# A change to a kernel

A Trainium2 kernel in raw Bass. Each change is traced through the code before it is run; then its result is given, and at the end why.

## The inputs

From the reference program:

~~~python
kernel_name = 'mk_gnn_preln_d4_gnn_r8_50d02f'
~~~

The reference program's inputs, by name, type and shape:

~~~text
x: float32 [12500, 32]
src: int32 [200000]
dst: int32 [200000]
edge_attr_3: float32 [200000, 3]
edge_weight: float32 [200000]
L1_gnn_stn1_w: float32 [125, 1, 64]
L1_gnn_stn1_b: float32 [64]
L1_gnn_stn2_w: float32 [125, 64, 64]
L1_gnn_stn2_b: float32 [64]
L1_gnn_stn3_w: float32 [64, 64]
L1_gnn_stn3_b: float32 [64]
L1_gnn_stn4_w: float32 [64, 3]
L1_gnn_stn4_b: float32 [3]
L1_gnn_conv_w: float32 [125, 32, 32]
L1_gnn_conv_b: float32 [32]
L3_gnn_W_gat: float32 [32, 128]
L3_gnn_attn_l: float32 [4, 32]
L3_gnn_attn_r: float32 [4, 32]
L3_gnn_W_ih: float32 [96, 128]
L3_gnn_W_hh: float32 [96, 32]
L3_gnn_b_ih: float32 [96]
L3_gnn_b_hh: float32 [96]
~~~

## The kernel

This version passes the check below. Parts that the changes do not touch are left out, as marked.

~~~python
from contextlib import ExitStack
import concourse.bass as bass
from concourse import mybir
F32 = mybir.dt.float32
I32 = mybir.dt.int32
BF16 = mybir.dt.bfloat16
ALU = mybir.AluOpType
ACT = mybir.ActivationFunctionType
AX = mybir.AxisListType.X
P = 128
N = 12500
E = 200000
D = 32
NB = -(-N // P)
NP = NB * P
L = 1568
SC = 16
SN = L // SC
NBIN = NB + 1
CH = 8
RING = 4
T = 1664
NC = T // CH
NI = NC // RING
ROWS = (NC + 1) * CH * P
WA, WB = 8, 4
PIECE = NC // 8
PT = PIECE * CH
FULL = E // L
# ... lines 30 to 35 stand in the diff
    def __init__(self, nc, name):
        self.nc, self.name, self.stack, self.sems = nc, name, ExitStack(), []
    def sb(self, name, shape, dt=F32):
        return self.stack.enter_context(self.nc.sbuf_tensor(f"{self.name}_{name}", shape, dt))
    def ps(self, name, shape, dt=F32):
        return self.stack.enter_context(self.nc.psum_tensor(f"{self.name}_{name}", shape, dt))
# ... lines 42 to 53 left out
def at(ap, k):
# ... lines 55 to 57 left out
    return ap[bass.ds(k, 1)].rearrange(f"a {' '.join(names)} -> (a {names[0]}) {' '.join(names[1:])}")
def part(tile, k, size):
    return tile[:, bass.ds(k * size, size)]
# ... lines 61 to 69 left out
def constants(nc, k):
    with Phase(nc, "cst") as ph:
        made = ph.sem("made")
        raw = ph.sb("raw", [P, T], I32)
        with nc.Block() as block:
            @block.gpsimd
            def _(pool):
                pool.iota(raw[:, :], pattern=[[1, T]], base=0, channel_multiplier=0).then_inc(made, 1)
                pool.iota(k["part_i"][:, :], pattern=[[0, 1]], base=0, channel_multiplier=1).then_inc(made, 1)
                pool.memset(k["ident"][:, :], 0.0).then_inc(made, 1)
# ... lines 80 to 92 left out
                dve.tensor_copy(k["ident_b"][:, :], k["ident"][:, :])
# ... lines 94 to 107 left out
def layernorm_relu(nc, name, xs, hs, table, width=D):
# ... lines 109 to 142 left out
def sort_edges(nc, name, k, key, fields, rec, W, beside=None):
    with Phase(nc, name) as ph:
        recs = ph.sb("recs", [P, L, W])
        blk = ph.sb("blk", [P, L])
        onehot = ph.sb("onehot", [P, 2, SC, NBIN], BF16)
# ... lines 148 to 154 left out
def count_edges(nc, name, k, key, fields, rec, W, recs, blk, onehot, base, step_blk, hist, rank, total):
    with Phase(nc, name) as ph:
# ... lines 157 to 200 left out
        with nc.Block() as block:
            @block.scalar
            def _(act):
                def body(i):
                    for q in range(2):
                        wait(act, hot[q], i)
                        act.activation(step_blk[:, q], part(blk, i * 2 + q, SC), ACT.Copy).then_inc(taken[q], 1)
# ... lines 208 to 220 left out
            def _(pe):
                def step(i, first, last):
                    for q in range(2):
                        pe.wait_ge(hot[q], i + 1)
                        for j in range(SC):
                            ins = pe.matmul(hist[0:NBIN, 0:1], onehot[:, q, j, :], k["ones_b"][:, 0:1],
                                            start=first and q == 0 and j == 0, stop=last and q == 1 and j == SC - 1,
                                            skip_group_check=True)
                        ins.then_inc(counted[q], 1)
# ... lines 230 to 237 left out
        with nc.Block() as block:
            @block.vector
            def _(dve):
# ... lines 241 to 271 left out
                dve.tensor_scalar(spread[0:NB, :], k["iota"][0:NB, :], small[0:NB, 2:3], None,
                                  ALU.is_ge).then_inc(ended_ready, 1)
# ... lines 274 to 276 left out
            def _(pe):
                pe.wait_ge(tiles_ready, 1)
                pe.matmul(rank[0][0:NBIN, 0:1], k["before"][0:NBIN, 0:NBIN], tiles, start=True,
                          stop=True).then_inc(start_found, 1)
# ... lines 281 to 289 left out
                ins.then_inc(keep_found, 1)
# ... lines 291 to 294 left out
                ins.then_inc(ended_found, 1)
def place_edges(nc, name, k, rec, W, recs, blk, onehot, base, step_blk, hist, rank, total, beside):
    with Phase(nc, name) as ph:
# ... lines 298 to 306 left out
        G = SC // 4
        step_taken, step_filled, step_hot, step_ranked, step_placed, scattered = (
            [ph.sem(f"{n}{q}") for q in range(2)] for n in ("st", "sf", "sh", "sr", "sp", "sc"))
        with nc.Block() as block:
            @block.scalar
            def _(act):
                def body(i):
                    done, gone = snap(act, i + 1), snap(act, i * (16 * SC))
                    for q in range(2):
                        wait(act, step_placed[q], i)
                        act.activation(step_blk[:, q], part(blk, i * 2 + q, SC), ACT.Copy).then_inc(step_taken[q], 1)
                        wait(act, scattered[q], gone)
                        act.activation(step_rec[:, q], part(recs, i * 2 + q, SC), ACT.Copy).then_inc(step_filled[q], 1)
# ... lines 320 to 364 left out
            def _(pe):
                def body(i):
                    done = snap(pe, i + 1)
                    for q in range(2):
# ... lines 369 to 389 left out
                        ins.then_inc(step_ranked[q], 1)
# ... lines 391 to 412 left out
class TablesBeside:
# ... lines 414 to 416 left out
        self.k, self.src, self.K, self.weights, self.tables = k, src, K, weights, tables
        self.plane, self.n = 25 * F, 125 * F // self.PIECE_COLS
    def reserve(self, ph, bank):
        n = self.n
        self.taken = ph.sb("taken", [P, 1, self.K])
        self.turned = ph.sb("turned", [P, P])
        self.product = ph.sb("product", [P, 5 * self.plane])
        self.bank, self.z_ps = bank, [ph.ps(f"z{b}", [P, 512]) for b in range(2)]
        self.copied, self.transposed, self.moved = (ph.sem(n) for n in ("copied", "transposed", "moved"))
        self.made, self.read = ([ph.sem(f"{name}{g}") for g in range(n)] for name in ("made", "read"))
        self.stored = [ph.sem(f"stored{a}") for a in range(5)]
    def take(self, act, pieces, before, after):
        for g in pieces:
# ... lines 430 to 434 left out
            act.activation(self.product[:, o:o + self.PIECE_COLS], self.z_ps[g % 2][:, 0:self.PIECE_COLS],
                           ACT.Copy).then_inc(self.read[g], 1)
    def scalar(self, act, i, q):
        before, after = snap(act, i * 2 + q), snap(act, i * 2 + (q + 1))
        wait(act, self.transposed, before)
        act.activation(self.taken[:, :, :], self.src[:, bass.ds(i * 2 + q, 1), 0:self.K], ACT.Copy).then_inc(self.copied, 1)
# ... lines 441 to 444 left out
        act.activation(self.turned[0:self.K, :], self.bank[0:self.K, 0:P], ACT.Copy).then_inc(self.moved, 1)
# ... lines 446 to 448 left out
    def turn(self, pe, i, q):
        pe.wait_ge(self.copied, snap(pe, i * 2 + (q + 1)))
        wait(pe, self.moved, snap(pe, i * 2 + q))
        pe.nop(nofuse=True)
        pe.transpose(self.bank[0:self.K, 0:P], self.taken[:, 0, :], self.k["ident"][:, :]).then_inc(self.transposed, 1)
    def multiply(self, pe, i, q):
        before, after = snap(pe, i * 2 + q), snap(pe, i * 2 + (q + 1))
# ... lines 456 to 474 left out
R2 = dict(lo=0, keep=8, idx=(16, 24), w=32, words=96)
R3 = dict(lo=0, keep=8, idx=(16,), w=24, words=88)
# ... lines 477 to 493 left out
    dve.tensor_tensor(s["w2"][:, :, :, 1], s["pos"][:, :, :], s["cell"][:, :, :], ALU.subtract)
    dve.drain()
    dve.tensor_scalar(s["w2"][:, :, :, 0], s["w2"][:, :, :, 1], -1.0, 1.0, ALU.mult, ALU.add)
    dve.drain()
    dve.tensor_tensor(s["bc"][:, :, :, :], s["w2"][:, :, 1, :].unsqueeze(3).to_broadcast([P, PT, 2, 2]),
                      s["w2"][:, :, 2, :].unsqueeze(2).to_broadcast([P, PT, 2, 2]), ALU.mult)
    dve.drain()
def prepare_by_source(nc, k, rec, r1, r2):
    with Phase(nc, "pa") as ph:
# ... lines 503 to 506 left out
        odd, even, w_a, t0, t1, t2 = (ph.sb(n, [P, PT]) for n in ("odd", "even", "w_a", "t0", "t1", "t2"))
        ends = ph.sb("ends", [P, PT, 2])
        corners = ph.sb("corners", [P, PT, 2, 4])
# ... lines 510 to 516 left out
        with nc.Block() as block:
# ... lines 518 to 526 left out
            def _(dve):
                def body(i):
                    for q in range(2):
# ... lines 530 to 539 left out
                        w2 = s["w2"][:, :, :, :].rearrange("p t a w -> p (t a) w")
# ... lines 541 to 548 left out
                        ia, ib, ic = (s["cell"][:, :, n] for n in range(3))
# ... lines 550 to 574 left out
                        for o, t, rows in zip(R2["idx"], (t0, t1), (75.0, 50.0)):
                            dve.scalar_tensor_tensor(two[:, q, :, o:o + CH].bitcast(I32), by_chunk(col), rows, by_chunk(t[:, :]),
                                                     ALU.mult, ALU.add)
                        dve.tensor_copy(one[:, q, :, R1["col"]:R1["col"] + CH].bitcast(I32), by_chunk(col))
                        for dst, rr in ((one[:, q], R1), (two[:, q], R2)):
                            dve.tensor_copy(dst[:, :, rr["lo"]:rr["lo"] + CH], by_chunk(lo))
                            dve.tensor_copy(dst[:, :, rr["keep"]:rr["keep"] + CH], by_chunk(part(k["keep"], n, PT)))
# ... lines 582 to 584 left out
            def _(act):
                def body(i):
                    for q in range(2):
                        n = i * 2 + q
                        act.wait_ge(computed[q], i + 1)
                        act.activation(one[:, q, :, R1["hats"]:], knots[:, :, :].rearrange("p (c t) n -> p c (t n)", t=CH * 3), ACT.Copy)
                        act.activation(two[:, q, :, R2["w"]:], corners[:, :, :, :].rearrange("p (c t) a w -> p c (t a w)", t=CH), ACT.Copy)
# ... lines 592 to 595 left out
                looped(act, NC // PIECE // 2, body)
                for q in range(2):
                    act.wait_ge(stored[q], 32 * (NC // PIECE // 2))
def prepare_moved(nc, k, r1, moved, r3):
    with Phase(nc, "pm") as ph:
# ... lines 601 to 608 stand in the diff
        with nc.Block() as block:
            @block.sync
            def _(sp):
                def body(i):
                    for q in range(2):
# ... lines 614 to 619 left out
            def _(dve):
                def body(i):
                    for q in range(2):
                        n = i * 2 + q
                        dve.wait_ge(loaded[q], snap(dve, (i + 1) * 32))
                        if q:
                            dve.wait_ge(packed[0], i + 1)
                        else:
# ... lines 628 to 644 stand in the diff
                looped(dve, NC // PIECE // 2, body)
            @block.scalar
            def _(act):
                def body(i):
                    for q in range(2):
                        n = i * 2 + q
                        act.wait_ge(computed[q], i + 1)
                        act.activation(out[:, q, :, R3["w"]:], corners[:, :, :, :].rearrange("p (c t) a w -> p c (t a w)", t=CH), ACT.Copy)
                        act.drain().then_inc(packed[q], 1)
                        act.wait_ge(packed[q], i + 1)
                        act.dma_start(piece_of(r3, n), out[:, q]).then_inc(stored[q], 16)
# ... lines 656 to 658 left out
def prepare_by_target(nc, k, rec, r4):
    with Phase(nc, "pb") as ph:
        r = ph.sb("r", [P, PT, WB])
        out = ph.sb("out", [P, PIECE, R4["words"]])
        loaded, packed, stored = (ph.sem(n) for n in ("loaded", "packed", "stored"))
        rec3 = rec.rearrange("(c p t) w -> c p (t w)", p=P, t=CH)
# ... lines 665 to 711 left out
def segment_pass(nc, name, k, rec, r, gathers, outs, products, prepare=None, weigh=None, scale=None):
    words, ng = r["words"], len(gathers)
    with Phase(nc, name) as ph:
        recs = ph.sb("recs", [P, RING, words])
        rows = [ph.sb(f"rows{n}", [P, RING, CH, run]) for n, (_, _, run) in enumerate(gathers)]
        onehot = ph.sb("onehot", [P, 2, CH, P])
# ... lines 718 to 723 left out
        with nc.Block() as block:
            @block.sync
            def _(sp):
                def load(c, q, m):
                    wait(sp, chained[q], c(1, m - 1))
                    sp.dma_start(recs[:, q, :], at(rec, chunk(c, q, m))).then_inc(loaded[q], 16)
# ... lines 730 to 780 left out
            def _(pe):
                def multiply(c, q, m):
# ... lines 783 to 786 left out
                    for j in range(CH):
                        for out, operands in enumerate(products([t[:, q, j] for t in rows], q % 2, j, extra)):
                            for a, rhs in enumerate(operands):
                                ins = pe.matmul(sums[out](q % 2, j), onehot[:, q % 2, j, :], rhs,
                                                start=a == 0, stop=a == len(operands) - 1)
                    ins.then_inc(summed[q], 1)
                stages(pe, [(0, multiply)])
            @block.scalar
            def _(act):
                def store(c, q, m):
                    act.wait_ge(chained[q], c(1, m))
                    for t, (w, dram) in zip(carried, outs):
                        act.dma_start(at(dram, chunk(c, q, m)), t[:, q % 2].rearrange("p j w -> p (j w)")).then_inc(stored[q], 16)
# ... lines 800 to 804 left out
def block_sums(nc, name, k, results):
    READ = 28
    LAST_ROW = (NC - 1) * CH * P + CH - 1
    with Phase(nc, name) as ph:
        got = [ph.sem(f"got{n}") for n in range(3)]
        by_row = [bass.AP(dram.tensor, dram.offset, [[w, LAST_ROW + 1], [CH * w, P], [1, w]]) for w, dram, _ in results]
        def read(eng, n):
            with eng.Fori(n * READ, (n + 1) * READ) as b:
                row = eng.value_load(k["last"][0:1, bass.ds(b, 1)], min_val=0, max_val=LAST_ROW)
                for rows, (_, _, tile) in zip(by_row, results):
                    eng.dma_start(tile[:, bass.ds(b, 1), :].rearrange("p b w -> p (b w)"), at(rows, row)).then_inc(got[n], 16)
            eng.wait_ge(got[n], 16 * READ * len(results))
        with nc.Block() as block:
# ... lines 818 to 824 left out
            def _(pool):
                for w, dram, tile in results:
                    rows = dram.rearrange("c p (j w) -> (c p j) w", w=w)
                    for b in range(2 * READ, NB):
                        pool.indirect_dma_start(out=tile[:, b, :], out_offset=None, in_=rows,
# ... lines 830 to 850 stand in the diff
    per = 512 // M
    with Phase(nc, name) as ph:
        taken = ph.sb("taken", [P, 2, G, K])
        turned = ph.sb("turned", [P, 2, G * P])
        t_ps = [[ph.ps(f"t{r}{n}", [P, 512]) for n in range(2)] for r in range(2)]
        o_ps = [[ph.ps(f"o{r}{n}", [P, 512]) for n in range(-(-G // per))] for r in range(2)]
        copied, transposed, moved, multiplied, out_copied = (
            [ph.sem(f"{n}{r}") for r in range(2)] for n in ("copied", "transposed", "moved", "multiplied", "out_copied"))
        with nc.Block() as block:
            @block.scalar
            def _(act):
                def take(r, i):
                    wait(act, transposed[r], i)
                    act.activation(taken[:, r], part(src, i * 2 + r, G)[:, :, 0:K], ACT.Copy).then_inc(copied[r], 1)
                def copy_out(r, i):
                    act.wait_ge(multiplied[r], snap(act, i + 1))
                    for n, o in enumerate(o_ps[r]):
                        g = min(per, G - n * per)
                        act.activation(dst[:, bass.ds((i * 2 + r) * G + n * per, g), :],
                                       o[:, 0:g * M].rearrange("p (g m) -> p g m", m=M), ACT.Copy)
# ... lines 871 to 890 left out
            def _(pe):
                def transpose(r, i):
                    pe.wait_ge(copied[r], snap(pe, i + 1))
                    wait(pe, moved[r], i)
                    pe.nop(nofuse=True)
                    for g in range(G):
                        ins = pe.transpose(t_ps[r][g // 4][0:K, (g % 4) * P:(g % 4 + 1) * P], taken[:, r, g, :], k["ident"][:, :])
                    ins.then_inc(transposed[r], 1)
                def multiply(r, i):
                    pe.wait_ge(moved[r], snap(pe, i + 1))
                    wait(pe, out_copied[r], i)
                    for g in range(G):
                        ins = pe.matmul(o_ps[r][g // per][:, (g % per) * M:(g % per + 1) * M],
                                        turned[0:K, r, g * P:(g + 1) * P], weights, start=True, stop=True)
                    ins.then_inc(multiplied[r], 1)
# ... lines 906 to 916 left out
def turn_blocks(nc, name, k, src, K, blocks, dst):
    with Phase(nc, name) as ph:
        taken = ph.sb("taken", [P, 2, 4, K])
        t_ps = [ph.ps(f"t{r}", [P, 512]) for r in range(2)]
        copied, transposed, moved = ([ph.sem(f"{n}{r}") for r in range(2)] for n in ("copied", "transposed", "moved"))
        with nc.Block() as block:
            @block.scalar
            def _(act):
                def body(i):
                    for r in range(2):
                        wait(act, transposed[r], i)
                        act.activation(taken[:, r], part(src, i * 2 + r, 4), ACT.Copy).then_inc(copied[r], 1)
                looped(act, blocks // 8, body)
            @block.vector
            def _(dve):
                def body(i):
                    done = snap(dve, i + 1)
                    for r in range(2):
                        dve.wait_ge(transposed[r], done)
                        dve.tensor_copy(dst[0:K, bass.ds((i * 2 + r) * (4 * P), 4 * P)], t_ps[r][0:K, :]).then_inc(moved[r], 1)
                looped(dve, blocks // 8, body)
            @block.tensor
            def _(pe):
                def body(i):
                    done = snap(pe, i + 1)
                    for r in range(2):
                        pe.wait_ge(copied[r], done)
                        wait(pe, moved[r], i)
                        pe.nop(nofuse=True)
                        for g in range(4):
                            ins = pe.transpose(t_ps[r][0:K, g * P:(g + 1) * P], taken[:, r, g, :], k["ident"][:, :])
                        ins.then_inc(transposed[r], 1)
                looped(pe, blocks // 8, body)
def elu(nc, name, h, scale=None, bias=None):
    M = h.shape[2]
# ... lines 952 to 977 left out
def load(nc, name, pairs):
    with Phase(nc, name) as ph:
        moved = ph.sem("moved")
        with nc.Block() as block:
            @block.sync
            def _(sp):
                with nc.allow_non_contiguous_dma(reason="small transposed weights"):
                    for dst, src in pairs:
                        sp.dma_start(dst, src).then_inc(moved, 16)
                sp.wait_ge(moved, 16 * len(pairs))
# ... lines 988 to 994 left out
def by_tile(nc, name, k, table, w, spread):
    with Phase(nc, name) as ph:
        rows = ph.sb("rows", [P, T // P, P * w], BF16)
        got, stored = ph.sem("got"), ph.sem("stored")
        blocks = table.rearrange("(b p) w -> b (p w)", p=P)
        with nc.Block() as block:
            @block.gpsimd
            def _(pool):
                for n in range(T // P):
                    pool.indirect_dma_start(out=rows[:, n, :], out_offset=None, in_=blocks,
                                            in_offset=bass.IndirectOffsetOnAxis(ap=k["tile_block"][:, n:n + 1], axis=0)
                                            ).then_inc(got, 16)
            @block.sync
            def _(sp):
                sp.wait_ge(got, 16 * (T // P))
                sp.dma_start(spread.rearrange("(n p) w -> p n w", p=P), rows[:, :, :]).then_inc(stored, 16)
                sp.wait_ge(stored, 16)
def turn_steps(ph, k, recs, lo, loaded, per_load, users_done, onehot, turned, t_ps, hot, transposed, copied):
    def make_hot(dve):
        def step(c, q, m):
# ... lines 1015 to 1017 left out
            for j in range(CH):
                dve.tensor_scalar(onehot[:, q % 2, j, :], k["iota"][:, 0:P], recs[:, q, lo + j:lo + j + 1], None, ALU.is_equal)
            dve.drain().then_inc(hot[q], 1)
        return step
    def transpose(pe):
        def step(c, q, m):
            free, n = two_before(q, m)
# ... lines 1025 to 1031 stand in the diff
        def step(c, q, m):
# ... lines 1033 to 1046 stand in the diff
        raw = ph.sb("raw", [P, RING, CH, WA])
        tabs = ph.sb("tabs", [P, RING, CH, 3 * W], BF16)
# ... lines 1049 to 1057 stand in the diff
        z = [ph.sb(f"z{r}", [P, weights.shape[1]]) for r in range(2)]
        picked, z_stored = ([ph.sem(f"{n}{r}") for r in range(2)] for n in ("picked", "z_stored"))
        z_made, z_read = ([[ph.sem(f"{n}{q}{g}") for g in range(GROUPS)] for q in range(RING)] for n in ("z_made", "z_read"))
        loaded, gathered, hot, transposed, copied, looked, finished, stored = (
            ph.ring(n) for n in ("ld", "ga", "ho", "tr", "co", "lo", "fi", "st"))
        make_hot, transpose, copy = turn_steps(ph, k, recs, R1["lo"], loaded, 48, finished, onehot, turned, t_ps,
                                               hot, transposed, copied)
        rec3 = rec.rearrange("(c p t) w -> c p (t w)", p=P, t=CH)
        spread4 = spread.rearrange("(c t) (n w) -> c n t w", t=CH, w=3 * W)
        with nc.Block() as block:
            @block.sync
            def _(sp):
                def step(c, q, m):
# ... lines 1071 to 1075 left out
                def store_z(c, q, m):
                    if q % 2:
                        sp.wait_ge(z_read[q][GROUPS - 1], c(1, m))
                        sp.dma_start(at(z_table, c.i * 2 + (q // 2 + 2 * (m - 1))), z[q // 2][:, :]).then_inc(z_stored[q // 2], 16)
                stages(sp, [(0, step), (2, store_z)])
# ... lines 1081 to 1083 left out
            def _(pool):
                def step(c, q, m):
# ... lines 1086 to 1096 left out
            def _(dve):
# ... lines 1098 to 1110 left out
                def pick(c, q, m):
                    if q % 2 == 0:
                        wait(dve, z_made[q + 1][GROUPS - 1], c(1, m - 1))
                        dve.tensor_copy(operand[0:K, q // 2, :],
                                        turned_src[0:K, bass.ds((c.i * 2 + q // 2) * P, P)]).then_inc(picked[q // 2], 1)
                stages(dve, [(0, pick), (0, make_hot(dve)), (1, finish)])
            @block.tensor
            def _(pe):
                def look_up(c, q, m):
                    free, n = two_before(q, m)
                    pe.wait_ge(copied[q], c(1, m))
                    pe.wait_ge(loaded[q], c(48, m))
                    wait(pe, finished[free], c(1, n))
                    for j in range(CH):
                        ins = pe.matmul(l_ps[q % 2][:, j * 3 * W:(j + 1) * 3 * W], turned[:, q % 2, j * P:(j + 1) * P], tabs[:, q, j, :],
                                        start=True, stop=True)
                    ins.then_inc(looked[q], 1)
                def multiply(c, q, m):
                    if q % 2 == 0:
                        pe.wait_ge(picked[q // 2], c(1, m))
                    for g in range(GROUPS):
                        if g >= 2:
                            pe.wait_ge(z_read[q][g - 2], c(1, m))
# ... lines 1134 to 1140 stand in the diff
            def _(act):
                def store(c, q, m):
                    act.wait_ge(finished[q], c(1, m))
                    act.dma_start(at(moved, chunk(c, q, m)), out[:, q % 2].rearrange("p t w -> p (t w)")).then_inc(stored[q], 16)
                def take(c, q, m):
                    if q % 2 == 0:
                        wait(act, z_stored[q // 2], c(16, m - 1))
# ... lines 1148 to 1154 stand in the diff
def max_pass(nc, k, r4, table, kept_rows, maxima):
    W = D + 4
    HALF = CH // 2
    with Phase(nc, "mx") as ph:
        recs = ph.sb("recs", [P, RING, R4["words"]])
        rows = ph.sb("rows", [P, RING, CH, W])
# ... lines 1161 to 1164 left out
        banks = [ph.ps(f"s{n}", [P, 512]) for n in range(CH)]
# ... lines 1166 to 1169 left out
        with nc.Block() as block:
            @block.sync
            def _(sp):
                def step(c, q, m):
                    wait(sp, chained[q], c(1, m - 1))
                    sp.dma_start(recs[:, q, :], at(r4, chunk(c, q, m))).then_inc(loaded[q], 16)
                def keep_rows(c, q, m):
                    sp.wait_ge(gathered[q], c(16 * CH, m))
                    sp.dma_start(at(kept_rows, chunk(c, q, m)), rows[:, q].rearrange("p j w -> p (j w)")).then_inc(rows_stored[q], 16)
                stages(sp, [(0, step), (2, keep_rows)])
# ... lines 1180 to 1182 left out
            def _(pool):
                def step(c, q, m):
# ... lines 1185 to 1195 left out
            def _(dve):
# ... lines 1197 to 1206 left out
                def chain(c, q, m):
                    free, n = two_before(q, m)
                    dve.tensor_scalar(drop[:, :], recs[:, q, R4["keep"]:R4["keep"] + CH], -1.0, NEG, ALU.add, ALU.mult)
                    for h in range(2):
                        dve.wait_ge(scored[q][h], c(1, m))
                        for j in range(HALF * h, HALF * (h + 1)):
                            ins = dve.tensor_reduce(tile_max[:, j, :], banks[j][:, :].rearrange("p (h e) -> p h e", e=P), axis=AX, op=ALU.max)
                        ins.then_inc(reduced[q][h], 1)
# ... lines 1215 to 1224 left out
            def _(pe):
                def score(c, q, m):
# ... lines 1227 to 1229 left out
                    for h in range(2):
                        wait(pe, reduced[free][h], c(1, n))
                        for j in range(HALF * h, HALF * (h + 1)):
                            pe.matmul(banks[j][:, :], other[:, q % 2, j, :], k["ident_b"][:, :].unsqueeze(1).to_broadcast([P, 4, P]),
                                      start=True, stop=False, skip_group_check=True)
                            for head in range(4):
                                ins = pe.matmul(banks[j][:, head * P:(head + 1) * P],
                                                rows[:, q, j, D + head:D + head + 1].to_broadcast([P, P]), k["ident"][:, :],
                                                start=False, stop=head == 3, skip_group_check=True)
                        ins.then_inc(scored[q][h], 1)
# ... lines 1240 to 1248 left out
def attention_pass(nc, k, r4, kept_rows, spread, result):
    W, OUT = 8, 4 * D + 4
    with Phase(nc, "at") as ph:
        recs = ph.sb("recs", [P, RING, R4["words"]])
        rows = ph.sb("rows", [P, RING, CH, D + 4])
        tabs = ph.sb("tabs", [P, RING, CH, 3 * W], BF16)
        own = ph.sb("own", [P, CH, W])
        onehot = ph.sb("onehot", [P, RING, CH, P])
        turned = ph.sb("turned", [P, 2, CH * P], BF16)
# ... lines 1258 to 1260 left out
        t_ps = [ph.ps(f"t{b}", [P, 512]) for b in range(2)]
        s_ps = [[ph.ps(f"s{r}{b}", [P, 512]) for b in range(3)] for r in range(2)]
        l_ps = [s[2][:, 512 - CH * 3 * W:512] for s in s_ps]
        loaded, hot, transposed, copied, looked, scored, powered, built, summed, chained, stored = (
# ... lines 1265 to 1268 left out
        with nc.Block() as block:
            @block.sync
            def _(sp):
                def step(c, q, m):
# ... lines 1273 to 1275 left out
                    sp.dma_start(rows[:, q].rearrange("p j w -> p (j w)"), at(kept_rows, n)).then_inc(loaded[q], 16)
# ... lines 1277 to 1290 left out
            def _(dve):
# ... lines 1292 to 1305 left out
                def weigh(c, q, m):
# ... lines 1307 to 1325 left out
            def _(pe):
                def transpose(c, q, m):
                    before, n = one_before(q, m)
                    pe.wait_ge(hot[q], c(1, m))
                    wait(pe, copied[before], c(1, n))
                    for j in range(CH):
                        ins = pe.transpose(t_ps[j // 4][:, (j % 4) * P:(j % 4 + 1) * P], onehot[:, q, j, :], k["ident"][:, :])
                    ins.then_inc(transposed[q], 1)
                def look_up(c, q, m):
                    free, n = two_before(q, m)
                    pe.wait_ge(copied[q], c(1, m))
                    wait(pe, chained[free], c(1, n))
                    for j in range(CH):
                        ins = pe.matmul(l_ps[q % 2][:, j * 3 * W:(j + 1) * 3 * W], turned[:, q % 2, j * P:(j + 1) * P], tabs[:, q, j, :],
                                        start=True, stop=True)
                    ins.then_inc(looked[q], 1)
                def multiply(c, q, m):
# ... lines 1343 to 1345 left out
                    for j in range(CH):
                        ins = pe.matmul(s_ps[q % 2][j // 3][:, (j % 3) * OUT:(j % 3 + 1) * OUT], onehot[:, q, j, :],
                                        weighted[:, q % 2, j, :], start=True, stop=True)
                    ins.then_inc(summed[q], 1)
                stages(pe, [(2, multiply), (1, look_up), (0, transpose)])
            @block.scalar
            def _(act):
                def copy(c, q, m):
# ... lines 1354 to 1356 left out
                    for b in range(2):
                        act.activation(turned[:, q % 2, b * 4 * P:(b + 1) * 4 * P], t_ps[b][:, :], ACT.Copy)
                    act.drain().then_inc(copied[q], 1)
# ... lines 1360 to 1370 left out
def spline_gnn(nc, x, src, dst, edge_attr, edge_weight, stn1_w, stn1_b, stn2_w, stn2_b, stn3_w, stn3_b, stn4_w, stn4_b,
               conv_w, conv_b, w_gat, attn_l, attn_r, w_ih, w_hh, b_ih, b_hh, out):
    def dram(name, shape, dt=F32):
        return nc.dram_tensor(name, shape, dt, kind="Internal").ap()
    rec_src, rec_dst = dram("rec_src", [ROWS, WA]), dram("rec_dst", [ROWS, WB])
    r1, r2, r3, r4 = (dram(f"r{n}", [NC, P, r["words"]]) for n, r in enumerate((R1, R2, R3, R4), 1))
    h_table = dram("h_table", [NP, D])
# ... lines 1378 to 1384 stand in the diff
    q_table, kept_rows = dram("q_table", [NP, D + 4]), dram("kept_rows", [NC, P, CH * (D + 4)])
    maxima = dram("maxima", [NC, P, CH * 4])
    m_parts, m_spread = dram("m_parts", [NP, 24], BF16), dram("m_spread", [T, P * 24], BF16)
    sums_att = dram("sums_att", [NC, P, CH * 132])
    with ExitStack() as whole:
        def sb(name, shape, dt=F32):
            return whole.enter_context(nc.sbuf_tensor(name, shape, dt))
        k = {"iota": sb("iota", [P, T]), "part": sb("part", [P, 1]), "part_i": sb("part_i", [P, 1], I32),
             "ident": sb("ident", [P, P]), "before": sb("before", [P, P]), "ident_b": sb("ident_b", [P, P], BF16),
             "before_b": sb("before_b", [P, P], BF16), "ones": sb("ones", [P, P]), "ones_b": sb("ones_b", [P, P], BF16),
             "keep": sb("keep", [P, T]), "last": sb("last", [P, NB], I32), "tile_block": sb("tile_block", [P, T // P], I32)}
        xs, hs_padded = sb("xs", [P, NB, D]), sb("hs", [P, NZ, D])
        hs = hs_padded[:, 0:NB, :]
        degree = sb("degree", [P, NB])
        def add_to_x(name, sums, scale=None, bias=None):
            def work(dve):
                if scale is not None:
                    dve.tensor_tensor(sums[:, :, :], sums[:, :, :], scale.unsqueeze(2).to_broadcast([P, NB, D]), ALU.mult)
                    dve.drain()
                if bias is not None:
                    dve.tensor_tensor(sums[:, :, :], sums[:, :, :], bias.unsqueeze(1).to_broadcast([P, NB, D]), ALU.add)
# ... lines 1406 to 1415 left out
        def knot_products(ph):
            bc = ph.sb("bc", [P, CH, 5, 5])
# ... lines 1418 to 1430 left out
        segment_pass(nc, "p1", k, r1, R1, [(h_table, R1["col"], D)], [(D, sums_d), (126, sums_knots)],
                     lambda rows, r, j, extra: [[rows[0]], [extra["knots"][:, r, j, :]]], prepare=knot_products)
        with Phase(nc, "tables") as ph:
            h1 = ph.sb("h1", [P, NB, 64])
            with Phase(nc, "first") as ph1:
                knots, sums = ph1.sb("knots", [P, NB, 126]), ph1.sb("sums", [P, NB, D])
                w1, b1 = ph1.sb("w1", [125, 64]), ph1.sb("b1", [P, 64])
                load(nc, "lw1", [(w1[:, :], stn1_w), (b1[:, :], stn1_b.partition_broadcast(P))])
# ... lines 1439 to 1445 left out
                transform(nc, "t1", k, knots, 125, w1[:, :], 64, h1)
                elu(nc, "e1", h1, degree[:, :], b1[:, :])
            layernorm_relu(nc, "ln1", xs, hs, None)
            w2 = ph.sb("w2", [64, 125 * 64])
            load(nc, "lw2", [(w2[:, :].rearrange("i (n o) -> i n o", o=64), stn2_w.rearrange("n i o -> i n o"))])
            sort_edges(nc, "sb", by_dst, dst, [(src, 1, I32), (edge_weight, 1, F32)], rec_dst, WB,
                       TablesBeside(k, h1, 64, w2, 64, [
                           ((0, 2, 4), z_even.rearrange("(b p a m) f -> b p a (m f)", p=P, a=3, m=25)),
# ... lines 1454 to 1460 stand in the diff
            w3, w4 = ph.sb("w3", [64, 64]), ph.sb("w4", [64, 4])
            on_vector(nc, "w40", lambda dve: dve.memset(w4[:, :], 0.0))
            load(nc, "lw3", [(b2[:, :], stn2_b.partition_broadcast(P)), (b3[:, :], stn3_b.partition_broadcast(P)),
                             (b4[:, :], stn4_b.partition_broadcast(P)), (w3[:, :], stn3_w), (w4[:, 0:3], stn4_w)])
            with Phase(nc, "pairs") as ph1:
                pairs = ph1.sb("pairs", [P, NB, 128])
                block_sums(nc, "bs2", k, [(128, sums_pairs, pairs)])
                on_vector(nc, "pair", lambda dve: dve.tensor_tensor(h2[:, :, :], pairs[:, :, 0:64], pairs[:, :, 64:], ALU.add))
# ... lines 1469 to 1472 left out
            on_vector(nc, "t4b", lambda dve: dve.tensor_tensor(t[:, :, 0:3], t[:, :, 0:3],
                                                               b4[:, :].unsqueeze(1).to_broadcast([P, NB, 3]), ALU.add))
            rest, parts = ph.sb("rest", [P, NB, 4]), ph.sb("parts", [P, NB, 3, 4], BF16)
            on_vector(nc, "tp", lambda dve: split_parts(dve, t[:, :, :], rest[:, :, :], parts))
            load(nc, "st4", [(t_table.rearrange("(b p) w -> p b w", p=P), t[:, :, :]),
# ... lines 1478 to 1491 stand in the diff
            block_sums(nc, "bs3", k, [(4 * D, sums_pairs, quads)])
            def fold_quads(dve):
                dve.tensor_tensor(quads[:, :, 0:2 * D], quads[:, :, 0:2 * D], quads[:, :, 2 * D:], ALU.add)
                dve.drain()
                dve.tensor_tensor(sums[:, :, :], quads[:, :, 0:D], quads[:, :, D:2 * D], ALU.add)
# ... lines 1497 to 1499 left out
        segment_pass(nc, "p2", by_dst, r4, R4, [(h_table, R4["col"], D)], [(D, sums_d)],
                     lambda rows, r, j, extra: [[rows[0]]], scale=R4["w"])
# ... lines 1502 to 1506 left out
        with Phase(nc, "heads") as ph:
# ... lines 1508 to 1510 left out
            load(nc, "lg", [(gat[:, :], w_gat), (attn[:, 0, :], attn_l.partition_broadcast(D)),
# ... lines 1512 to 1563 left out
def fold_heads(nc, gat_t, ih_t, from_heads):
    with Phase(nc, "fh") as ph:
        ps, done = ph.ps("ps", [P, 512]), ph.sem("done")
        with nc.Block() as block:
            @block.tensor
            def _(pe):
                pe.matmul(ps[:, 0:3 * D], gat_t[:, :], ih_t[:, :], start=True, stop=True).then_inc(done, 1)
# ... lines 1571 to 1624 left out
~~~

## The check

Each version is built for the chip and then run in the instruction-level simulator with its race detector on. The run must end, and the outputs must be finite and agree with the reference within bounds. A version can fail by a data race, a semaphore race, a deadlock, NaN or inf, wrong values, a read of memory that it has not written, or a refusal by the build. The simulator fills memory that was never written with NaN and refuses most reads of bytes that still belong to an earlier tile.

## Change 1, to the kernel above

~~~diff
--- before.py
+++ after.py
@@ -30,6 +30,7 @@
 REST = E - FULL * L
 LASTN = N - (NB - 1) * P
 NEG = float(2.0 ** 100)
+KW = 2 * 25 * 3
 NZ = 2 * NI
 assert P * L >= E and L % SC == 0 and T >= NB + E / P and NC % RING == 0 and NC % 8 == 0 and NZ >= NB and NZ % 8 == 0 and SN == NB and NB % 14 == 0
 class Phase:
@@ -601,8 +602,8 @@
         old = ph.sb("old", [P, 2, PIECE, 24])
         u = ph.sb("u", [P, 2, PIECE, CH * 3])
         s = cells(ph)
-        t0 = ph.sb("t0", [P, PT])
-        corners = ph.sb("corners", [P, PT, 2, 4])
+        t0, t1 = ph.sb("t0", [P, PT]), ph.sb("t1", [P, PT])
+        corners = ph.sb("corners", [P, PT, 4, 2])
         out = ph.sb("out", [P, 2, PIECE, R3["words"]])
         loaded, computed, packed, stored = (
             [ph.sem(f"{n}{q}") for q in range(2)] for n in ("loaded", "computed", "packed", "stored"))
@@ -628,17 +629,20 @@
                             wait(dve, packed[1], i)
                         wait(dve, stored[q], snap(dve, i * 16))
                         spline_cells(dve, u[:, q, :, :].rearrange("p c (t a) -> p (c t) a", a=3), s)
-                        dve.tensor_tensor(corners[:, :, :, :], s["w2"][:, :, 0, :].unsqueeze(3).to_broadcast([P, PT, 2, 4]),
-                                          s["bc"][:, :, :, :].rearrange("p t b c -> p t (b c)").unsqueeze(2).to_broadcast([P, PT, 2, 4]),
+                        dve.tensor_tensor(corners[:, :, :, :], s["w2"][:, :, 0, :].unsqueeze(2).to_broadcast([P, PT, 4, 2]),
+                                          s["bc"][:, :, :, :].rearrange("p t b c -> p t (b c)").unsqueeze(3).to_broadcast([P, PT, 4, 2]),
                                           ALU.mult)
                         ia, ib, ic = (s["cell"][:, :, n] for n in range(3))
                         dve.scalar_tensor_tensor(t0[:, :], ib, 5.0, ic, ALU.mult, ALU.add)
-                        dve.drain()
-                        dve.scalar_tensor_tensor(t0[:, :], ia, 25.0, t0[:, :], ALU.mult, ALU.add)
+                        dve.tensor_scalar(t1[:, :], ia, 2.0, 73.0, ALU.is_ge, ALU.mult)
+                        dve.drain()
+                        dve.scalar_tensor_tensor(t0[:, :], t0[:, :], 3.0, ia, ALU.mult, ALU.add)
+                        dve.drain()
+                        dve.tensor_tensor(t0[:, :], t0[:, :], t1[:, :], ALU.add)
                         dve.drain()
                         o = R3["idx"][0]
                         dve.scalar_tensor_tensor(out[:, q, :, o:o + CH].bitcast(I32), old[:, q, :, R1["col"]:R1["col"] + CH].bitcast(I32),
-                                                 125.0, t0[:, :].rearrange("p (c t) -> p c t", t=CH), ALU.mult, ALU.add)
+                                                 float(KW), t0[:, :].rearrange("p (c t) -> p c t", t=CH), ALU.mult, ALU.add)
                         dve.tensor_copy(out[:, q, :, 0:CH], old[:, q, :, 0:CH])
                         dve.tensor_copy(out[:, q, :, R3["keep"]:R3["keep"] + CH], old[:, q, :, R1["keep"]:R1["keep"] + CH])
                         dve.drain().then_inc(computed[q], 1)
@@ -830,21 +834,21 @@
                                                 in_offset=bass.IndirectOffsetOnAxis(ap=k["last"][:, b:b + 1], axis=0)
                                                 ).then_inc(got[2], 16)
                 pool.wait_ge(got[2], 16 * (NB - 2 * READ) * len(results))
-def corners_of(rows, groups, run):
-    return [bass.AP(t.tensor, t.offset + o * run, [t.ap[0], [5 * run, 2], [1, 2 * run]])
+def corners_of(rows, groups, run, step):
+    return [bass.AP(t.tensor, t.offset + o * run, [t.ap[0], [step * run, 2], [1, 2 * run]])
             for t, first in zip(rows, groups) for o in first]
-def corner_products(groups, run, width):
+def corner_products(groups, run, step, width):
     def of(rows, r, j, extra):
-        corners = corners_of(rows, groups, run)
-        return [corners if width == 4 * run else [v[:, b, :] for v in corners for b in range(2)]]
+        corners = corners_of(rows, groups, run, step)
+        return [corners if width == 4 * run else [v[:, pair, :] for v in corners for pair in range(2)]]
     return of
-def weigh_corners(r, groups, run):
+def weigh_corners(r, groups, run, step):
     def of(dve, rec, rows):
-        w = rec[:, r["w"]:r["w"] + 8 * CH].rearrange("p (t a b c) -> p t a b c", t=CH, a=2, b=2)
+        w = rec[:, r["w"]:r["w"] + 8 * CH].rearrange("p (t g b c) -> p t g b c", t=CH, g=2, b=2)
         for j in range(CH):
-            for a, v in enumerate(corners_of([t[:, j] for t in rows], groups, run)):
+            for g, v in enumerate(corners_of([t[:, j] for t in rows], groups, run, step)):
                 v = v.rearrange("p b (c f) -> p b c f", c=2)
-                dve.tensor_tensor(v, v, w[:, j, a].unsqueeze(3).to_broadcast([P, 2, 2, run]), ALU.mult)
+                dve.tensor_tensor(v, v, w[:, j, g].unsqueeze(3).to_broadcast([P, 2, 2, run]), ALU.mult)
     return of
 def transform(nc, name, k, src, K, weights, M, dst):
     G = 7
@@ -1025,7 +1029,7 @@
             pe.wait_ge(hot[q], c(1, m))
             wait(pe, copied[free], c(1, n))
             for j in range(CH):
-                ins = pe.transpose(t_ps[q % 2][j // 4][:, (j % 4) * P:(j % 4 + 1) * P], onehot[:, q % 2, j, :], k["ident"][:, :])
+                ins = pe.transpose(t_ps[q % 2][:, j * P:(j + 1) * P], onehot[:, q % 2, j, :], k["ident_b"][:, :])
             ins.then_inc(transposed[q], 1)
         return step
     def copy(act):
@@ -1033,14 +1037,12 @@
             free, n = two_before(q, m)
             act.wait_ge(transposed[q], c(1, m))
             wait(act, users_done[free], c(1, n))
-            for b in range(2):
-                act.activation(turned[:, q % 2, b * 4 * P:(b + 1) * 4 * P], t_ps[q % 2][b][:, :], ACT.Copy)
-            act.drain().then_inc(copied[q], 1)
+            act.activation(turned[:, q % 2, :], t_ps[q % 2][:, :], ACT.Copy).then_inc(copied[q], 1)
         return step
     return make_hot, transpose, copy
 def move_pass(nc, k, rec, r1, table, spread, moved, turned_src, K, weights, z_table):
     W = 4
-    GROUPS = 4
+    GROUPS = 5
     PIECE_Z = weights.shape[1] // (2 * GROUPS)
     with Phase(nc, "mv") as ph:
         recs = ph.sb("recs", [P, RING, 24])
@@ -1049,9 +1051,9 @@
         own = ph.sb("own", [P, CH, W])
         rows = ph.sb("rows", [P, 2, CH, W])
         out = ph.sb("out", [P, 2, CH, 3])
-        onehot = ph.sb("onehot", [P, 2, CH, P])
+        onehot = ph.sb("onehot", [P, 2, CH, P], BF16)
         turned = ph.sb("turned", [P, 2, CH * P], BF16)
-        t_ps = [[ph.ps(f"t{r}{b}", [P, 512]) for b in range(2)] for r in range(2)]
+        t_ps = [ph.ps(f"t{r}", [P, CH * P], BF16) for r in range(2)]
         l_ps = [ph.ps(f"l{r}", [P, 512]) for r in range(2)]
         z_ps = [ph.ps(f"z_ps{r}", [P, 512]) for r in range(2)]
         operand = ph.sb("operand", [P, 2, P])
@@ -1134,7 +1136,7 @@
                         else:
                             wait(pe, z_read[(q + 3) % RING][GROUPS - 2 + g], c(1, m if q else m - 1))
                         o = ((q % 2) * GROUPS + g) * PIECE_Z
-                        pe.matmul(z_ps[g % 2][:, 0:PIECE_Z], operand[0:K, q // 2, :], weights[:, o:o + PIECE_Z],
+                        pe.matmul(z_ps[(q * GROUPS + g) % 2][:, 0:PIECE_Z], operand[0:K, q // 2, :], weights[:, o:o + PIECE_Z],
                                   start=True, stop=True).then_inc(z_made[q][g], 1)
                 stages(pe, [(0, transpose(pe)), (1, look_up), (0, multiply)])
             @block.scalar
@@ -1148,7 +1150,8 @@
                     for g in range(GROUPS):
                         act.wait_ge(z_made[q][g], c(1, m))
                         o = ((q % 2) * GROUPS + g) * PIECE_Z
-                        act.activation(z[q // 2][:, o:o + PIECE_Z], z_ps[g % 2][:, 0:PIECE_Z], ACT.Copy).then_inc(z_read[q][g], 1)
+                        act.activation(z[q // 2][:, o:o + PIECE_Z], z_ps[(q * GROUPS + g) % 2][:, 0:PIECE_Z],
+                                       ACT.Copy).then_inc(z_read[q][g], 1)
                 stages(act, [(0, copy(act)), (1, store), (0, take)])
                 for q in range(RING):
                     act.wait_ge(stored[q], 16 * NI)
@@ -1378,7 +1381,7 @@
     sums_d, sums_knots = dram("sums_d", [NC, P, CH * D]), dram("sums_knots", [NC, P, CH * 126])
     sums_pairs = dram("sums_pairs", [NC, P, CH * 128])
     z_even, z_odd = dram("z_even", [NP * 75, 64]), dram("z_odd", [NP * 50, 64])
-    z_conv = dram("z_conv", [NZ * P * 125, D])
+    z_conv = dram("z_conv", [NZ * P * KW, D])
     t_table = dram("t_table", [NP, 4])
     t_parts, t_spread = dram("t_parts", [NP, 12], BF16), dram("t_spread", [T, P * 12], BF16)
     moved = dram("moved", [NC, P, CH * 3])
@@ -1454,7 +1457,7 @@
                            ((1, 3), z_odd.rearrange("(b p a m) f -> b p a (m f)", p=P, a=2, m=25))]))
         prepare_by_target(nc, by_dst, rec_dst, r4)
         segment_pass(nc, "c2", k, r2, R2, [(z_even, R2["idx"][0], 7 * 64), (z_odd, R2["idx"][1], 7 * 64)], [(128, sums_pairs)],
-                     corner_products(((0,), (0,)), 64, 128), weigh=weigh_corners(R2, ((0,), (0,)), 64))
+                     corner_products(((0,), (0,)), 64, 5, 128), weigh=weigh_corners(R2, ((0,), (0,)), 64, 5))
         with Phase(nc, "dense") as ph:
             h2, h3, t = ph.sb("h2", [P, NB, 64]), ph.sb("h3", [P, NB, 64]), ph.sb("t", [P, NB, 4])
             b2, b3, b4 = ph.sb("b2", [P, 64]), ph.sb("b3", [P, 64]), ph.sb("b4", [P, 3])
@@ -1478,14 +1481,16 @@
                              (t_parts.rearrange("(b p) w -> p b w", p=P), parts[:, :, :, :].rearrange("p b s w -> p b (s w)"))])
             by_tile(nc, "bt", k, t_parts, 12, t_spread)
         with Phase(nc, "moving") as ph:
-            w5, turned = ph.sb("w5", [D, 125 * D]), ph.sb("turned", [D, NZ * P])
-            load(nc, "lw5", [(w5[:, :].rearrange("i (n o) -> i n o", o=D), conv_w.rearrange("n i o -> i n o"))])
+            w5, turned = ph.sb("w5", [D, KW * D]), ph.sb("turned", [D, NZ * P])
+            w5_planes = w5[:, :].rearrange("i (h n a o) -> i h n a o", h=2, a=3, o=D)
+            load(nc, "lw5", [(w5_planes[:, h, :, a, :], conv_w[(2 * h + a) * 25:(2 * h + a + 1) * 25].rearrange("n i o -> i n o"))
+                             for h in range(2) for a in range(3)])
             turn_blocks(nc, "tb", k, hs_padded, D, NZ, turned)
             move_pass(nc, k, rec_src, r1, t_table, t_spread, moved, turned, D, w5,
-                      z_conv.rearrange("(b p m) f -> b p (m f)", p=P, m=125))
+                      z_conv.rearrange("(b p m) f -> b p (m f)", p=P, m=KW))
         prepare_moved(nc, k, r1, moved, r3)
-        segment_pass(nc, "c3", k, r3, R3, [(z_conv, R3["idx"][0], 32 * D)], [(4 * D, sums_pairs)],
-                     corner_products(((0, 25),), D, 4 * D), weigh=weigh_corners(R3, ((0, 25),), D))
+        segment_pass(nc, "c3", k, r3, R3, [(z_conv, R3["idx"][0], 20 * D)], [(4 * D, sums_pairs)],
+                     corner_products(((0, 15),), D, 3, 4 * D), weigh=weigh_corners(R3, ((0, 15),), D, 3))
         with Phase(nc, "third") as ph:
             quads, sums, b5 = ph.sb("quads", [P, NB, 4 * D]), ph.sb("sums", [P, NB, D]), ph.sb("b5", [P, D])
             load(nc, "lb5", [(b5[:, :], conv_b.partition_broadcast(P))])
~~~

### Trace

1. The diff, hunk by hunk.
 - `KW = 2 * 25 * 3` = 150.
 - prepare_moved: adds `t1`, reshapes `corners` to [P, PT, 4, 2], new index arithmetic, factor 150.
 - `corners_of`, `corner_products`, `weigh_corners` take a `step`.
 - turn_steps: transposes go to one bf16 bank per parity with `ident_b`; one ACT copy carries `copied[q]` and the drain goes.
 - move_pass: GROUPS 4 to 5, bf16 `onehot`, two `t_ps`, `z_ps` chosen by `(q * GROUPS + g) % 2`.
 - z_conv has 150 rows per node; w5 has six planes; c3 gathers 20*D with step 3 and groups (0, 15).

2. New weight layout. `w5_planes` is "i (h n a o)", so row r of a node is h*75 + n*3 + a, holding conv_w row (2h+a)*25 + n. h=0 gives planes 0, 1, 2; h=1 gives 2, 3, 4. The last slice is 100:125, inside 125 rows. Six DMAs write all 2*25*3 = 150 columns of D, so w5 has no unwritten bytes. `load` waits 16*6. Source and destination are both [32, 25, 32].

3. Index arithmetic. t0 = 5*ib + ic; t1 = 73 if ia >= 2; then 3*t0 + ia + t1. For ia=1, ib=2, ic=3: 39+1 = 40, the row with n=13, a=1. For ia=2: 3n+75, h=1 a=0, plane 2. For ia=3: 3n+76, plane 3, and its partner 3n+77 is plane 4. ia=1's partner is a=2, plane 2. Each pair (ia, ia+1) is adjacent inside one half. The old five-wide grid with two corners per axis requires cells 0 to 3; the largest start is 3*18+1+75 = 130, and 130+20 = 150, the node's end. For h=0 the largest is 54+1+20 = 75. The gather stays among written rows. The largest product, 12499*150+130, is near 1.87 million, below 2^24, so fp32 is exact.

4. Is t1 or t0 read too early on VectorE? The Trainium skill's VectorE page warns that the engine's own pipeline flush does not protect a same-engine read after write. Here an explicit `dve.drain()` follows the t0 and t1 writes, another follows 3*t0+ia, and a third follows the addition. The reuse of t1 in the next q comes after those drains and `computed[q]`. `ia` reads `s["cell"]`, which was settled inside spline_cells before the previous code read it at the same place. Ordered.

5. Weight order. corners is w2[a] in the last axis and bc = (b c) in the third: eight values (b, c, a). The scalar copy packs "(t a w)", giving the same order. weigh_corners reads g=b, b=c, c=a. `corners_of` with groups (0, 15), step 3: offset 0 covers rows 0,1 and 3,4; offset 15 covers 15,16 and 18,19. In row units b is +15, c is +3, a is +1. These match. The last element is 15*32+96+64 = 640 = 20*D. The two views do not overlap, so the in-place multiplies are independent.

6. c3 products: width 128 = 4*D, so two operands of 2 x 64 accumulate over b, leaving (c, a, f). fold_quads adds all four 32-wide parts, so a reordering of them does not matter. c2 passes step 5 and run 64, with g equal to a there; its addresses are as before, and its `pair` selection over the second axis is only a rename.

7. The bf16 transposes. `t_ps` is [P, 1024] bf16 = 2048 bytes, one bank. onehot and `ident_b` are bf16, and the output dtype equals the input dtype. Can eight transposes in one bank spoil each other? The Trainium skill's PSUM page says a 2-byte transpose writes pairs as one word, and that each lands properly with unit step, even runs and 4-byte starts; slices of 128 elements start at 256-byte multiples. Clearing bits leaves data, and nothing accumulates in this bank. Values are 0 and 1, exact. `ident_b` is written in constants.

8. ACT copy: source 1024 bf16 elements from PSUM, legal to read, destination SBUF bf16. Does losing the drain let look_up read `turned` early? The increment now sits on the only activation writing it, and an engine-attached increment fires on completion. Look_up waits `copied[q]`. PE reuses `t_ps[q % 2]` only after `copied[free]`, two chunks before, with the same parity. The rewrite of `turned[:, q % 2]` still waits `users_done[free]`. Bank sharing between PE and ACT is closed too.

9. Did the removed drain protect the `take` writes to z? store_z waits `z_read[q][4]` for odd q, on the last activation of the tile. Earlier groups lie on the same strict-FIFO ACT queue. Within one odd q no drain stood between groups before either, so store_z already relied on the last activation's increment; even-q activations now rely on it likewise, and most are also chained through PE: group g waits z_read[g-2], and q+1's first two groups wait for q's groups 3 and 4. Every even-q group is thus seen by PE before z_made of the odd q, which ACT waits for.

10. z_ps parity. q=0: banks 0,1,0,1,0; q=1: 1,0,1,0,1; q=2 as q=0; q=3 as q=1. For g>=2 the wait on g-2 names the same bank. For g=0 the wait is on the former q's group 3: at q=1, bank 1, and q=0 group 3 used bank 1. For g=1, group 4 used bank 0, and q=1 g=1 uses bank 0. At wrap, q=3 group 3 used 18%2 = 0 and q=0 g=0 uses 0; group 4 used 1, g=1 uses 1. First trip q=0 waits c(1, m-1), the earlier lap; PE and ACT use the same expression. A mixed bank does not arise, and the waits only look backward, so no cycle is added.

11. Sizes. PIECE_Z = 4800/10 = 480, under 512. Offsets run to 9*480+480 = 4800. PSUM: 2+2+2 = 6 banks. z_made and z_read take 40 semaphores, with four from picked and z_stored and 32 from rings: 76. SBUF: z grows 6400 bytes, w5 3200, onehot drops 4096; the named tiles sum near 162 KiB. t1 adds 832 bytes. c3's rows shrink from 131072 to 81920 bytes. z_table and z tiles are both 4800 wide, and z_conv holds NZ*P*150 rows, matching the view.

12. Weighing. The gather construction and two_before's body are left out, but their arguments keep the same form. Riskiest is the reuse of the z banks with odd GROUPS, closed by `z_ps[(q * GROUPS + g) % 2]` on both engines with the `GROUPS - 2 + g` wait; next is the drain-free copy, closed by its own `then_inc(copied[q], 1)`. No fault was found; the forecast is a pass.

Verdict before the run: it passes the check (chance of passing: 88 in 100).

### Result

The version passed the check.

## Why change 1 passed

A near version failed with a data race:

~~~text
PsumBankConflict: PSUM bank conflict (core 0): Activation READ(mv_z_ps0) and the earlier PE WRITE(mv_z_ps0) both use PSUM bank 4, partitions 0-31, and nothing orders them: the earlier instruction is PE instruction #20644 and engine Activation is only synchronized with PE instructions through #20627.
Prior Instruction I-7548 :  PE Matmult wait:S[mv_z_read03]>=1 out=[dt.float32@mv_z_ps0_set:[[512, 128], [1, 480]]] in=[dt.float32@moving_w5_set+2400:[[4800, 32], [1, 480]], dt.float32@mv_operand_set:[[256, 32], [1, 128]]] start_tensor_calc=True stop_tensor_calc=True tile_size=(32, 128) tile_position=(0, 0)  update:S[mv_z_made10]++1
[cut]
~~~

From that version to this one:

~~~diff
--- before.py
+++ after.py
@@ -1137,5 +1137,5 @@
                             wait(pe, z_read[(q + 3) % RING][GROUPS - 2 + g], c(1, m if q else m - 1))
                         o = ((q % 2) * GROUPS + g) * PIECE_Z
-                        pe.matmul(z_ps[g % 2][:, 0:PIECE_Z], operand[0:K, q // 2, :], weights[:, o:o + PIECE_Z],
+                        pe.matmul(z_ps[(q * GROUPS + g) % 2][:, 0:PIECE_Z], operand[0:K, q // 2, :], weights[:, o:o + PIECE_Z],
                                   start=True, stop=True).then_inc(z_made[q][g], 1)
                 stages(pe, [(0, transpose(pe)), (1, look_up), (0, multiply)])
@@ -1151,5 +1151,6 @@
                         act.wait_ge(z_made[q][g], c(1, m))
                         o = ((q % 2) * GROUPS + g) * PIECE_Z
-                        act.activation(z[q // 2][:, o:o + PIECE_Z], z_ps[g % 2][:, 0:PIECE_Z], ACT.Copy).then_inc(z_read[q][g], 1)
+                        act.activation(z[q // 2][:, o:o + PIECE_Z], z_ps[(q * GROUPS + g) % 2][:, 0:PIECE_Z],
+                                       ACT.Copy).then_inc(z_read[q][g], 1)
                 stages(act, [(0, copy(act)), (1, store), (0, take)])
                 for q in range(RING):
~~~

The change is most exposed where five z groups per chunk share two banks. For the first two groups, PE waits on `z_read[(q + 3) % RING][GROUPS - 2 + g]`, the previous chunk's groups 3 and 4. That protects a write only if the last read of the bank being written is the awaited read, or one before it on the Activation queue.

With `z_ps[(q * GROUPS + g) % 2]`, chunk 0 uses banks 0, 1, 0, 1, 0 and chunk 1 uses 1, 0, 1, 0, 1. Chunk 1's group 0 awaits group 3, both bank 1; group 1 awaits group 4, both bank 0. The wrap agrees too: chunk 3's groups 3 and 4 use 0 and 1, as do chunk 0's groups 0 and 1.

The near version used `z_ps[g % 2]`. I-7548 waits `mv_z_read03`, a read of bank slot 1, yet writes `mv_z_ps0` and updates `mv_z_made10`. Weight offset 2400 is 5 * 480, confirming chunk 1, group 0. Activation's conflicting read is chunk 0's group 4, also in `mv_z_ps0`: it is the only read of that bank between `mv_z_read03` and Activation's wait on `mv_z_made10`.

In the kernel before, four groups made `GROUPS - 2 + g` have the parity of g, so `g % 2` was enough. The code and message give the ordering rule; the skill's PSUM page confirms that PE writes and ScalarE reads of one bank and quadrant must not overlap.

The trace in hindsight. The forecast was right. Step 10 decided it: its bank lists, its wait on groups 3 and 4, and its wrap values 18%2 = 0 and bank 1 all recount correctly. The pass settles, for the simulator, the 150-row index arithmetic of step 3, the weight order of step 5, and the drain-free copy of step 8. Step 3 inferred the cell range 0 to 3 from the old layout, since the clamping in `spline_cells` is left out. Step 8 relied on the left-out `two_before` for the earlier chunk of equal parity. Behaviour on the chip was not run.

To carry over. When the group count of a two-bank rotation becomes odd, list the bank of each write beside the bank of the read its wait names, across the chunk boundary and the ring wrap.
